# A change to a kernel

A Trainium2 kernel in Tile for eight cores. Each change is traced through the code before it is run; then its result is given, and at the end why.

## The inputs

From the reference program:

~~~python
kernel_name = 'mk_adaln_d1_jaxref_r8_816e53'
~~~

The reference program's inputs, by name, type and shape, before any split over the cores:

~~~text
L0_attn_x: bfloat16 [32, 256, 128]
L0_attn_W_q: bfloat16 [128, 1024]
L0_attn_W_k: bfloat16 [128, 1024]
L0_attn_W_v: bfloat16 [128, 1024]
L0_attn_W_gate: bfloat16 [128, 1024]
L0_attn_b_gate: bfloat16 [1024]
L0_attn_W_o: bfloat16 [1024, 128]
L0_ffn_shared_gate: bfloat16 [256, 128]
L0_ffn_shared_up: bfloat16 [256, 128]
L0_ffn_shared_down: bfloat16 [128, 256]
L0_ffn_gate_w: bfloat16 [8, 128, 256]
L0_ffn_up_w: bfloat16 [8, 128, 256]
L0_ffn_down_w: bfloat16 [8, 256, 128]
L0_ffn_router_w: bfloat16 [8, 128]
L0_ffn_routing_bias: bfloat16 [8]
L0_c: bfloat16 [32, 128]
L0_wmod: bfloat16 [128, 768]
~~~

## The kernel

This version passes the check below. Lines that stand in the diff are not repeated here, as marked.

~~~python
import contextlib
import concourse.bass as bass
from concourse import mybir
BF = mybir.dt.bfloat16
HF = mybir.dt.float16
F32 = mybir.dt.float32
F32R = mybir.dt.float32r
U32 = mybir.dt.uint32
ACT = mybir.ActivationFunctionType
OP = mybir.AluOpType
CORES = ("core_a", "core_b", "hbm")
def input_shard_spec():
    return {"L0_attn_x": (CORES, None, None), "L0_c": (CORES, None)}
def kernel(tc, ins, outs):
    nc = tc.nc
    out = outs[0]
    NB, T, D = 4, 256, 128
    NT = NB * 2
    NTOK = NB * T
    HP = 8
    NE = 9
    with contextlib.ExitStack() as ctx:
        const = ctx.enter_context(tc.sbuf_pool(name="const", bufs=1))
        work = ctx.enter_context(tc.sbuf_pool(name="work", bufs=2))
# ... lines 25 to 42 stand in the diff
        wo = load("wo", [128, HP, D], ins["L0_attn_W_o"].rearrange("(n p) d -> p n d", p=128), const)
        sg_n = load("sg_n", [128, 2, D], ins["L0_ffn_shared_gate"].rearrange("(n p) h -> p n h", p=128))
# ... lines 45 to 51 stand in the diff
        nc.sync.dma_start(out=uw[:, 0:8, :], in_=ins["L0_ffn_up_w"].rearrange("e h i -> h e i"))
        dw = const.tile([128, NE, 2, D], BF, name="dw")
# ... lines 54 to 63 stand in the diff
        ident4 = const.tile([NB, NB], F32, name="ident4")
        tri(ident4[:], NB, OP.is_equal)
        ident = const.tile([128, 128], HF, name="ident")
        tri(ident[:], 128, OP.is_equal)
        mask = const.tile([128, 2, 128], HF, name="mask")
        tri(mask[:, 0, :], 128, OP.is_ge)
        tri(mask[:, 1, :], 128, OP.is_ge)
        tneg = const.tile([128, 128], HF, name="tneg")
        nc.gpsimd.tensor_scalar(out=tneg[:], in0=mask[:, 0, :], scalar1=1.0, scalar2=None, op0=OP.subtract)
        identb = const.tile([128, 128], BF, name="identb")
# ... lines 74 to 94 stand in the diff
        qt = const.tile([128, HP, NTOK], F32R, name="qt")
        kt = const.tile([128, HP, NTOK], F32R, name="kt")
        modT = const.tile([128, 6, NB], F32, name="modT")
        ca1 = const.tile([128, NB], F32, name="ca1")
        cb1 = const.tile([128, NB], F32, name="cb1")
# ... lines 100 to 112 stand in the diff
                                 start=True, stop=True)
# ... lines 114 to 145 stand in the diff
                    nc.tensor.matmul(pa[:, i, :], lhsT=L[:, i, ch], rhs=(tneg[:] if i % 2 == 0 else mask[:, 0, :]),
                                     start=True, stop=True)
                eq = early.tile([128, NTOK], F32, name="eq", bufs=2)
# ... lines 149 to 176 stand in the diff
                    nc.tensor.transpose(pw[:, n * 128:(n + 1) * 128], src[:, n, :], identb[:])
                nc.scalar.copy(dst[:, 8, :], pw[:, 0:256])
            pw = small.tile([128, 1024], BF, name="pw", tag="small")
            for n in range(2):
                nc.tensor.transpose(pw[:, n * 128:(n + 1) * 128], sd_n[:, n * 128:(n + 1) * 128], identb[:])
            nc.tensor.transpose(pw[:, 256:264], rw_n[:], identb[0:8, 0:8])
            nc.scalar.copy(dw[:, 8, :, :], pw[:, 0:256].rearrange("p (n h) -> p n h", n=2))
# ... lines 184 to 245 stand in the diff
            nc.vector.reciprocal(rl[:], lg[:])
            probs = work.tile([128, 2, 8], F32, name="probs")
            nc.vector.tensor_tensor(out=probs[:], in0=sl[:], in1=rl[:], op=OP.mult)
            top = work.tile([128, 2, 8], F32, name="top")
# ... lines 250 to 274 stand in the diff
                nc.scalar.copy(wt[:], pwt[:].rearrange("p i t -> p (i t)"))
                wd = dram.tile([8, 256], HF, name=f"wd{b}")
# ... lines 277 to 329 stand in the diff
~~~

## The check

Each version is built for the chip and then run in the instruction-level simulator with its race detector on. The run must end, and the outputs must be finite and agree with the reference within bounds. A version can fail by a data race, a semaphore race, a deadlock, NaN or inf, wrong values, a read of memory that it has not written, or a refusal by the build. The simulator fills memory that was never written with NaN and refuses most reads of bytes that still belong to an earlier tile. Tile gives a tile its slot at its first write; tiles of one tag take their slots in the order in which the code first writes them, while other ready work may be reordered; a deadlock over slots is found when the kernel is built. The race detector takes semaphore waits and drains, with what follows from them, as order. Queue order serves between TensorE's matmuls and transposes, except in the row-tile case below; on another engine it does not order a compute instruction's write after an earlier compute instruction's read, whatever the distance. It also counts as data races, when nothing orders them, two engines on one PSUM bank and 32-partition quadrant, reads included; two matmuls from different row tiles of one tiling mode into one bank and quadrant; and two Pool instructions in which different Q7 cores both read or both write the same 16 partitions, the cores being counted from each operand's start partition. A wait on an engine's compute instruction covers its earlier compute instructions. Most reads of SBUF or PSUM bytes last written under another tensor's name are refused, padding included.

## Change 1, to the kernel above

~~~diff
--- before.py
+++ after.py
@@ -25,18 +25,20 @@
         early_ctx = ctx.enter_context(contextlib.ExitStack())
         early = early_ctx.enter_context(tc.sbuf_pool(name="early", bufs=1))
         dram = ctx.enter_context(tc.tile_pool(name="dram", bufs=1, space=bass.MemoryType.DRAM))
+        c_sb = const.tile([NB, D], BF, name="c_sb")
+        nc.scalar.dma_start(out=c_sb[:], in_=ins["L0_c"][:, :])
         x_sb = const.tile([128, NB, 2, D], BF, name="x_sb")
         nc.sync.dma_start(out=x_sb[:], in_=ins["L0_attn_x"].rearrange("b (p n) d -> p b n d", n=2))
-        c_sb = const.tile([NB, D], BF, name="c_sb")
-        nc.scalar.dma_start(out=c_sb[:], in_=ins["L0_c"][:, :])
         wmod = early.tile([128, 768], BF, name="wmod")
         nc.scalar.dma_start(out=wmod[:], in_=ins["L0_wmod"][:, :])
         def load(name, shape, src, pool=early):
             t = pool.tile(shape, BF, name=name)
             nc.sync.dma_start(out=t[:], in_=src)
             return t
+        bgz = early.tile([128, 1024], BF, name="bgz")
+        nc.gpsimd.memset(bgz[:], 0.0)
         wg = load("wg", [128, 1024], ins["L0_attn_W_gate"][:, :])
-        bg = load("bg", [1, 1024], ins["L0_attn_b_gate"].rearrange("(o f) -> o f", o=1))
+        nc.sync.dma_start(out=bgz[0:1, :], in_=ins["L0_attn_b_gate"].rearrange("(o f) -> o f", o=1))
         wv = load("wv", [128, 1024], ins["L0_attn_W_v"][:, :])
         wq = load("wq", [128, 1024], ins["L0_attn_W_q"][:, :])
         wk = load("wk", [128, 1024], ins["L0_attn_W_k"][:, :])
@@ -45,7 +47,8 @@
         su_n = load("su_n", [128, 2, D], ins["L0_ffn_shared_up"].rearrange("(n p) h -> p n h", p=128))
         sd_n = load("sd_n", [128, 256], ins["L0_ffn_shared_down"][:, :])
         rw_n = load("rw_n", [8, D], ins["L0_ffn_router_w"][:, :])
-        rb = load("rb", [1, 8], ins["L0_ffn_routing_bias"].rearrange("(o f) -> o f", o=1), const)
+        rb = const.tile([128, 8], BF, name="rb")
+        nc.sync.dma_start(out=rb[:], in_=ins["L0_ffn_routing_bias"].rearrange("(o f) -> o f", o=1).to_broadcast([128, 8]))
         gw = const.tile([128, NE, 256], BF, name="gw")
         nc.sync.dma_start(out=gw[:, 0:8, :], in_=ins["L0_ffn_gate_w"].rearrange("e h i -> h e i"))
         uw = const.tile([128, NE, 256], BF, name="uw")
@@ -54,10 +57,13 @@
         nc.sync.dma_start(out=dw[:, 0:8, :, :], in_=ins["L0_ffn_down_w"].rearrange("e (n p) h -> p e n h", p=128))
         ones_f = const.tile([128, 128], F32, name="ones_f")
         nc.vector.memset(ones_f[:], 1.0)
-        ones1 = const.tile([1, 128], HF, name="ones1")
-        nc.vector.memset(ones1[:], 1.0)
-        mhalf = const.tile([128, NT], F32, name="mhalf")
+        mhalf = const.tile([128, 4], F32, name="mhalf")
         nc.vector.memset(mhalf[:], -0.5)
+        warm = early.tile([128, 512], HF, name="warm")
+        nc.vector.memset(warm[:], 0.0)
+        row1 = const.tile([128, 128], HF, name="row1")
+        nc.vector.memset(row1[:], 0.0)
+        nc.vector.memset(row1[0:1, :], 1.0)
         def tri(t, n, op):
             nc.gpsimd.affine_select(out=t, in_=ones_f[0:n, 0:n], pattern=[[1, n]], compare_op=op, fill=0.0, base=0,
                                     channel_multiplier=-1)
@@ -74,21 +80,28 @@
         nc.gpsimd.tensor_copy(identb[:], ident[:])
         iota8 = const.tile([128, 8], F32, name="iota8")
         nc.gpsimd.iota(iota8[:], pattern=[[1, 8]], base=0, channel_multiplier=0, allow_small_or_imprecise_dtypes=True)
-        wmod32 = early.tile([128, 768], F32, name="wmod32")
-        nc.gpsimd.tensor_copy(wmod32[:, 0:256], wmod[:, 0:256])
-        nc.gpsimd.tensor_copy(wmod32[:, 256:768], wmod[:, 256:768])
-        def ln_stats(src, tag):
-            st = work.tile([128, 2, 6], F32, name="st" + tag)
-            mv = work.tile([128, 2, 2], F32, name="mv" + tag)
-            for i in range(2):
+        def ln(src, n, tag, act_slots):
+            st = work.tile([128, n, 6], F32, name="st" + tag)
+            mv = work.tile([128, n, 2], F32, name="mv" + tag)
+            for i in range(n):
                 nc.vector.bn_stats(out=st[:, i, :], in_=src(i))
-            for i in range(2):
+            for i in range(n):
                 nc.vector.bn_aggr(out=mv[:, i, :], in_=st[:, i, :])
-            var = work.tile([128, 2], F32, name="var" + tag)
+            rstd = work.tile([128, n], F32, name="rstd" + tag)
+            var = work.tile([128, n], F32, name="var" + tag)
             nc.vector.tensor_scalar(out=var[:], in0=mv[:, :, 1], scalar1=1e-5, scalar2=None, op0=OP.add)
-            rstd = work.tile([128, 2], F32, name="rstd" + tag)
-            nc.gpsimd.tensor_tensor(out=rstd[:], in0=var[:], in1=mhalf[:, 0:2], op=OP.pow)
-            return mv, rstd
+            nc.gpsimd.tensor_tensor(out=rstd[:], in0=var[:], in1=mhalf[:, 0:n], op=OP.pow)
+            xn = work.tile([128, n, D], HF, name="xn" + tag)
+            if act_slots:
+                nb = work.tile([128, n], F32, name="nb" + tag)
+                nc.vector.scalar_tensor_tensor(out=nb[:], in0=mv[:, :, 0], scalar=-1.0, in1=rstd[:], op0=OP.mult, op1=OP.mult)
+            for i in range(n):
+                if i in act_slots:
+                    nc.scalar.activation(xn[:, i, :], src(i), ACT.Identity, scale=rstd[:, i:i + 1], bias=nb[:, i:i + 1])
+                else:
+                    nc.vector.tensor_scalar(out=xn[:, i, :], in0=src(i), scalar1=mv[:, i, 0:1], scalar2=rstd[:, i:i + 1],
+                                            op0=OP.subtract, op1=OP.mult)
+            return xn
         hT = early.tile([128, NTOK], HF, name="hT")
         L = early.tile([128, NT, 1024], HF, name="L")
         v = const.tile([128, NT, 1024], HF, name="v")
@@ -100,13 +113,43 @@
         gab = const.tile([128, 2, NB, D], F32, name="gab")
         wog = const.tile([128, NB, HP, D], HF, name="wog")
         rwT = const.tile([128, 8], BF, name="rwT")
+        oTs = [const.tile([128, HP, 256], HF, name=f"oT{b}") for b in range(NB)]
+        def mask_all(dst, src):
+            nc.gpsimd.affine_select(out=dst, in_=src, pattern=[[0, 2], [0, 2], [1, 128]], compare_op=OP.is_ge, fill=0.0,
+                                    base=0, channel_multiplier=-1)
+        def scores(b, hp, dst):
+            t0 = b * 256
+            for h in range(2):
+                r = slice(h * 64, h * 64 + 64)
+                o3 = dst(h).rearrange("p (a f) -> p a f", a=3)
+                nc.tensor.matmul(o3[:, 0:3:2, :], lhsT=kt[r, hp, t0:t0 + 128], rhs=qt[r, hp, t0:t0 + 256], start=True, stop=True)
+                nc.tensor.matmul(o3[:, 1, :], lhsT=kt[r, hp, t0 + 128:t0 + 256], rhs=qt[r, hp, t0 + 128:t0 + 256],
+                                 start=True, stop=True)
+        def attend(b, hp, sc, po):
+            for h in range(2):
+                c0 = hp * 128 + h * 64
+                s3 = sc[:, h, :].rearrange("p (a f) -> p a f", a=3)
+                nc.tensor.matmul(po[h * 64:h * 64 + 64, :], lhsT=v[:, 2 * b, c0:c0 + 64], rhs=s3[:, 0:3:2, :],
+                                 start=True, stop=False)
+                nc.tensor.matmul(po[h * 64:h * 64 + 64, 128:256], lhsT=v[:, 2 * b + 1, c0:c0 + 64], rhs=s3[:, 1, :],
+                                 start=False, stop=True)
+        mask4 = mask[:].rearrange("p a t -> p (a t)")
         with tc.psum_pool(name="big", bufs=3) as big, tc.psum_pool(name="small", bufs=2) as small:
+            def spin(n):
+                for _ in range(n):
+                    pw_ = big.tile([128, 512], F32, name="pw_", tag="big")
+                    nc.tensor.matmul(pw_[:], lhsT=warm[:, 0:128], rhs=warm[:], start=True, stop=True)
             cs = const.tile([NB, D], F32, name="cs")
             nc.scalar.activation(cs[:], c_sb[:], ACT.Silu)
+            wmod32 = early.tile([128, 768], F32, name="wmod32")
+            nc.scalar.copy(wmod32[:, 0:256], wmod[:, 0:256])
+            nc.scalar.copy(wmod32[:, 256:768], wmod[:, 256:768])
+            spin(6)
             pct = small.tile([128, 512], F32, name="pct", tag="small")
             nc.tensor.transpose(pct[:, 0:NB], cs[:], ident4[:])
             csT = const.tile([128, NB], F32, name="csT")
             nc.vector.tensor_copy(csT[:], pct[:, 0:NB])
+            spin(4)
             pmod = small.tile([128, 512], F32, name="pmod", tag="small")
             for j in range(6):
                 nc.tensor.matmul(pmod[:, j * NB:(j + 1) * NB], lhsT=wmod32[:, j * 128:(j + 1) * 128], rhs=csT[:],
@@ -114,32 +157,47 @@
             nc.vector.tensor_copy(modT[:], pmod[:, 0:24].rearrange("p (j b) -> p j b", j=6))
             nc.vector.tensor_scalar(out=ca1[:], in0=modT[:, 1, :], scalar1=1.0, scalar2=None, op0=OP.add)
             nc.vector.tensor_scalar(out=cb1[:], in0=modT[:, 4, :], scalar1=1.0, scalar2=None, op0=OP.add)
-            for b in range(NB):
-                mv, rstd = ln_stats(lambda i: x_sb[:, b, i, :], "a")
-                xn = work.tile([128, 2, D], HF, name="xn")
-                for i in range(2):
-                    eng = nc.vector if i == 0 else nc.gpsimd
-                    eng.tensor_scalar(out=xn[:, i, :], in0=x_sb[:, b, i, :], scalar1=mv[:, i, 0:1], scalar2=rstd[:, i:i + 1],
-                                      op0=OP.subtract, op1=OP.mult)
-                pt = small.tile([128, 2, 128], HF, name="pt", tag="small")
-                for i in range(2):
-                    nc.tensor.transpose(pt[:, i, :], xn[:, i, :], ident[:])
-                nc.vector.tensor_scalar(out=hT[:, b * 256:(b + 1) * 256].rearrange("d (p i) -> d i p", i=2), in0=pt[:],
-                                        scalar1=ca1[:, b:b + 1], scalar2=modT[:, 0, b:b + 1], op0=OP.mult, op1=OP.add)
+            for bp in range(2):
+                xn = ln(lambda i: x_sb[:, bp * 2 + i // 2, i % 2, :], 4, "a", (1, 3))
+                for j in range(2):
+                    b = bp * 2 + j
+                    spin(3)
+                    pt = small.tile([128, 2, 128], HF, name="pt", tag="small")
+                    for i in range(2):
+                        nc.tensor.transpose(pt[:, i, :], xn[:, j * 2 + i, :], ident[:])
+                    nc.scalar.activation(hT[:, b * 256:(b + 1) * 256].rearrange("d (p i) -> d i p", i=2), pt[:], ACT.Identity,
+                                         scale=ca1[:, b:b + 1], bias=modT[:, 0, b:b + 1])
             for i in range(NT):
                 pz = big.tile([128, 1024], F32, name="pz", tag="big")
                 lhs = hT[:, i * 128:(i + 1) * 128]
                 for n in range(2):
                     cols = slice(n * 512, (n + 1) * 512)
                     nc.tensor.matmul(pz[:, cols], lhsT=lhs, rhs=wg[:, cols], start=True, stop=False)
-                    nc.tensor.matmul(pz[:, cols], lhsT=ones1[:], rhs=bg[:, cols], start=False, stop=True)
+                for n in range(2):
+                    cols = slice(n * 512, (n + 1) * 512)
+                    nc.tensor.matmul(pz[:, cols], lhsT=row1[:], rhs=bgz[:, cols], start=False, stop=True)
                 nc.scalar.activation(L[:, i, :], pz[:], ACT.Softplus, scale=-1.0)
                 pv = big.tile([128, 1024], F32, name="pv", tag="big")
                 for n in range(2):
                     cols = slice(n * 512, (n + 1) * 512)
                     nc.tensor.matmul(pv[:, cols], lhsT=lhs, rhs=wv[:, cols], start=True, stop=True)
                 nc.vector.tensor_copy(v[:, i, :], pv[:])
-            for hp in range(HP):
+            pg = small.tile([128, 512], F32, name="pg", tag="small")
+            for gi, j in ((0, 2), (1, 5)):
+                nc.tensor.matmul(pg[0:NB, gi * 128:(gi + 1) * 128], lhsT=csT[:], rhs=wmod32[:, j * 128:(j + 1) * 128],
+                                 start=True, stop=True)
+            gs = early.tile([NB, 256], F32, name="gs")
+            nc.vector.tensor_copy(gs[:], pg[0:NB, 0:256])
+            hs = early.tile([NB, 256], F32, name="hs")
+            nc.gpsimd.tensor_scalar(out=hs[:], in0=gs[:], scalar1=0.0, scalar2=0.5, op0=OP.is_ge, op1=OP.subtract)
+            mag = early.tile([NB, 256], F32, name="mag")
+            nc.gpsimd.tensor_tensor(out=mag[:], in0=gs[:], in1=hs[:], op=OP.mult)
+            nc.gpsimd.tensor_scalar(out=mag[:], in0=mag[:], scalar1=4.0, scalar2=0.5, op0=OP.mult, op1=OP.max)
+            nc.gpsimd.tensor_tensor(out=mag[:], in0=mag[:], in1=hs[:], op=OP.mult)
+            gd = dram.tile([2, NB, D], F32, name="gd")
+            nc.sync.dma_start(out=gd[:].rearrange("g b d -> b g d"), in_=mag[:].rearrange("b (g d) -> b g d", g=2))
+            nc.sync.dma_start(out=gab[:], in_=gd[:].unsqueeze(0).to_broadcast([128, 2, NB, D]))
+            def decay(hp):
                 ch = slice(hp * 128, (hp + 1) * 128)
                 pa = big.tile([128, NT, 128], F32, name="pa", tag="big")
                 for i in range(NT):
@@ -149,28 +207,58 @@
                 nc.scalar.activation(eq[:], pa[:].rearrange("p i t -> p (i t)"), ACT.Exp, scale=-1.0)
                 ek = early.tile([128, NTOK], F32, name="ek", bufs=2)
                 nc.scalar.activation(ek[:], pa[:].rearrange("p i t -> p (i t)"), ACT.Exp)
+                return eq, ek
+            def qk(hp, eq, ek):
+                ch = slice(hp * 128, (hp + 1) * 128)
                 for w_, e_, dst in ((wq, eq, qt), (wk, ek, kt)):
                     pq = big.tile([128, 1024], F32, name="pq", tag="big")
                     for n in range(2):
                         cols = slice(n * 512, (n + 1) * 512)
                         nc.tensor.matmul(pq[:, cols], lhsT=w_[:, ch], rhs=hT[:, cols], start=True, stop=True)
                     nc.vector.tensor_tensor(out=dst[:, hp, :], in0=pq[:], in1=e_[:], op=OP.mult)
-            for gi, j in ((0, 2), (1, 5)):
-                pg = small.tile([128, 512], F32, name="pg", tag="small")
-                for b in range(NB):
-                    nc.tensor.matmul(pg[:, b * 128:(b + 1) * 128], lhsT=csT[:, b:b + 1].to_broadcast([128, 128]),
-                                     rhs=wmod32[:, j * 128:(j + 1) * 128], start=True, stop=True)
-                gs = early.tile([128, 512], F32, name="gs")
-                nc.scalar.copy(gs[:], pg[:])
-                hs = early.tile([128, 512], F32, name="hs")
-                nc.gpsimd.tensor_scalar(out=hs[:], in0=gs[:], scalar1=0.0, scalar2=0.5, op0=OP.is_ge, op1=OP.subtract)
-                mag = early.tile([128, 512], F32, name="mag")
-                nc.gpsimd.tensor_tensor(out=mag[:], in0=gs[:], in1=hs[:], op=OP.mult)
-                nc.gpsimd.tensor_scalar(out=mag[:], in0=mag[:], scalar1=4.0, scalar2=0.5, op0=OP.mult, op1=OP.max)
-                nc.gpsimd.tensor_tensor(out=gab[:, gi].rearrange("p b d -> p (b d)"), in0=mag[:], in1=hs[:], op=OP.mult)
-            for b in range(NB):
-                nc.gpsimd.tensor_tensor(out=wog[:, b], in0=wo[:], in1=gab[:, 0, b, :].unsqueeze(1).to_broadcast([128, HP, D]),
-                                        op=OP.mult)
+            def early_scores(hp):
+                out_ = []
+                for b in range(2):
+                    ps = big.tile([128, 2, 512], F32, name="ps", tag="big")
+                    scores(b, hp, lambda h: ps[:, h, 0:384])
+                    sc = early.tile([128, 2, 384], HF, name="sce", bufs=4)
+                    if b == 1 and hp % 2 == 0:
+                        sf = early.tile([128, 2, 256], F32, name="sf", bufs=2)
+                        nc.scalar.copy(sf[:], ps[:, :, 0:256])
+                        nc.scalar.copy(sc[:, :, 256:384], ps[:, :, 256:384])
+                        mask_all(sc[:, :, 0:256].rearrange("p h (a t) -> p h a t", a=2), sf[:].rearrange("p h (a t) -> p h a t", a=2))
+                    else:
+                        nc.vector.tensor_tensor(out=sc[:, :, 0:256], in0=ps[:, :, 0:256],
+                                                in1=mask4.unsqueeze(1).to_broadcast([128, 2, 256]), op=OP.mult)
+                        nc.scalar.copy(sc[:, :, 256:384], ps[:, :, 256:384])
+                    out_.append(sc)
+                return out_
+            def early_attend(hp, scs):
+                po = small.tile([128, 2, 256], F32, name="po", tag="small")
+                for b in range(2):
+                    attend(b, hp, scs[b], po[:, b, :])
+                for b in range(2):
+                    nc.scalar.copy(oTs[b][:, hp, :], po[:, b, :])
+            E = {0: decay(0)}
+            E[1] = decay(1)
+            qk(0, *E[0])
+            S = {}
+            for hp in range(1, HP + 2):
+                if hp <= HP:
+                    S[hp - 1] = early_scores(hp - 1)
+                if hp >= 2:
+                    early_attend(hp - 2, S[hp - 2])
+                if hp + 1 < HP:
+                    E[hp + 1] = decay(hp + 1)
+                if hp < HP:
+                    qk(hp, *E[hp])
+                if hp == 1:
+                    for b in range(NB):
+                        nc.gpsimd.tensor_tensor(out=wog[:, b], in0=wo[:],
+                                                in1=gab[:, 0, b, :].unsqueeze(1).to_broadcast([128, HP, D]), op=OP.mult)
+                if hp == HP - 1:
+                    dummy = work.tile([1, 1], F32, name="dummy")
+                    nc.scalar.activation(dummy[:], ones_f[0:1, 0:1], ACT.Silu)
             for src, dst in ((sg_n, gw), (su_n, uw)):
                 pw = small.tile([128, 1024], BF, name="pw", tag="small")
                 for n in range(2):
@@ -184,62 +272,53 @@
             nc.scalar.copy(rwT[:], pw[:, 256:264])
         early_ctx.close()
         late = ctx.enter_context(tc.sbuf_pool(name="late", bufs=2, reuse_waits="tile"))
-        two = ctx.enter_context(tc.psum_pool(name="two", bufs=3, reuse_waits="tile"))
+        pA = ctx.enter_context(tc.psum_pool(name="pA", bufs=5, reuse_waits="tile"))
         one = ctx.enter_context(tc.psum_pool(name="one", bufs=1, reuse_waits="tile"))
-        def attention(b):
-            t0 = b * 256
-            oT = late.tile([128, HP, 256], HF, name="oT")
-            for hq in range(HP // 2):
-                po = one.tile([128, 2, 256], F32, name="po", tag="sm")
-                for hi in range(2):
-                    hp = hq * 2 + hi
-                    ps = two.tile([128, 2, 512], F32, name="ps", tag="two")
-                    for h in range(2):
-                        r = slice(h * 64, h * 64 + 64)
-                        o3 = ps[:, h, 0:384].rearrange("p (a f) -> p a f", a=3)
-                        nc.tensor.matmul(o3[:, 0:3:2, :], lhsT=kt[r, hp, t0:t0 + 128], rhs=qt[r, hp, t0:t0 + 256],
-                                         start=True, stop=True)
-                        nc.tensor.matmul(o3[:, 1, :], lhsT=kt[r, hp, t0 + 128:t0 + 256],
-                                         rhs=qt[r, hp, t0 + 128:t0 + 256], start=True, stop=True)
-                    sc = late.tile([128, 2, 384], HF, name="sc", bufs=4)
-                    nc.vector.tensor_tensor(out=sc[:, :, 0:256], in0=ps[:, :, 0:256],
-                                            in1=mask[:].rearrange("p a t -> p (a t)").unsqueeze(1).to_broadcast([128, 2, 256]), op=OP.mult)
-                    nc.scalar.copy(sc[:, :, 256:384], ps[:, :, 256:384])
-                    for h in range(2):
-                        c0 = hp * 128 + h * 64
-                        s3 = sc[:, h, :].rearrange("p (a f) -> p a f", a=3)
-                        nc.tensor.matmul(po[h * 64:h * 64 + 64, hi, :], lhsT=v[:, 2 * b, c0:c0 + 64], rhs=s3[:, 0:3:2, :],
-                                         start=True, stop=False)
-                        nc.tensor.matmul(po[h * 64:h * 64 + 64, hi, 128:256], lhsT=v[:, 2 * b + 1, c0:c0 + 64],
-                                         rhs=s3[:, 1, :], start=False, stop=True)
-                nc.scalar.copy(oT[:, hq * 2:hq * 2 + 2, :], po[:])
-            py = one.tile([128, 2, 128], F32, name="py", tag="sm")
+        def late_scores(b, hq):
+            res = []
+            for hi in range(2):
+                hp = hq * 2 + hi
+                ps = [pA.tile([128, 512], F32, name="ps", tag="A") for h in range(2)]
+                scores(b, hp, lambda h: ps[h][:, 0:384])
+                sc = late.tile([128, 2, 384], HF, name="sc", bufs=4)
+                for h in range(2):
+                    nc.vector.tensor_tensor(out=sc[:, h, 0:256], in0=ps[h][:, 0:256], in1=mask4, op=OP.mult)
+                    nc.scalar.copy(sc[:, h, 256:384], ps[h][:, 256:384])
+                res.append(sc)
+            return res
+        def late_attend(b, hq, scs):
+            po = one.tile([128, 2, 256], F32, name="po", tag="po")
+            for hi in range(2):
+                attend(b, hq * 2 + hi, scs[hi], po[:, hi, :])
+            nc.scalar.copy(oTs[b][:, hq * 2:hq * 2 + 2, :], po[:])
+        X2, H2T, H2W, PR, WT = {}, {}, {}, {}, {}
+        def chain0(b):
+            py = one.tile([128, 2, 128], F32, name="py", tag="misc")
             for i in range(2):
                 nc.tensor.matmul(py[:, i, :], lhsT=identb[:], rhs=x_sb[:, b, i, :], start=True, stop=False)
                 for hp in range(HP):
-                    nc.tensor.matmul(py[:, i, :], lhsT=oT[:, hp, :].rearrange("c (p i) -> c i p", i=2)[:, i, :],
+                    nc.tensor.matmul(py[:, i, :], lhsT=oTs[b][:, hp, :].rearrange("c (p i) -> c i p", i=2)[:, i, :],
                                      rhs=wog[:, b, hp, :], start=False, stop=(hp == HP - 1))
             x2 = work.tile([128, 2, D], F32, name="x2", bufs=NB)
             nc.scalar.copy(x2[:], py[:])
-            mv, rstd = ln_stats(lambda i: x2[:, i, :], "b")
-            xn2 = work.tile([128, 2, D], HF, name="xn2")
-            for i in range(2):
-                nc.gpsimd.tensor_scalar(out=xn2[:, i, :], in0=x2[:, i, :], scalar1=mv[:, i, 0:1], scalar2=rstd[:, i:i + 1],
-                                        op0=OP.subtract, op1=OP.mult)
-            pt = one.tile([128, 2, 128], HF, name="pt2", tag="sm")
+            X2[b] = x2
+            return ln(lambda i: x2[:, i, :], 2, "b", ())
+        def chain1(b, xn2):
+            pt = one.tile([128, 2, 128], HF, name="pt2", tag="misc")
             for i in range(2):
                 nc.tensor.transpose(pt[:, i, :], xn2[:, i, :], ident[:])
             h2T = work.tile([128, 256], HF, name="h2T")
             nc.scalar.activation(h2T[:], pt[:].rearrange("p i t -> p (i t)"), ACT.Identity, scale=cb1[:, b:b + 1],
                                  bias=modT[:, 3, b:b + 1])
-            pr = one.tile([128, 2, 8], F32, name="pr", tag="sm")
-            for i in range(2):
-                nc.tensor.matmul(pr[:, i, :], lhsT=h2T[:, i * 128:(i + 1) * 128], rhs=rwT[:], start=True, stop=False)
-                nc.tensor.matmul(pr[:, i, :], lhsT=ones1[:], rhs=rb[:], start=False, stop=True)
-            z0 = work.tile([128, 2, 8], F32, name="z0")
-            nc.vector.tensor_scalar(out=z0[:], in0=pr[:], scalar1=0.0, scalar2=1e-20, op0=OP.is_equal, op1=OP.mult)
+            H2T[b] = h2T
+        def chain2(b):
+            h2T = H2T[b]
+            pr = one.tile([128, 2, 8], F32, name="pr", tag="misc")
+            for i in range(2):
+                nc.tensor.matmul(pr[:, i, :], lhsT=h2T[:, i * 128:(i + 1) * 128], rhs=rwT[:], start=True, stop=True)
             lg = work.tile([128, 2, 8], F32, name="lg")
-            nc.vector.tensor_tensor(out=lg[:], in0=pr[:], in1=z0[:], op=OP.add)
+            nc.vector.tensor_tensor(out=lg[:], in0=pr[:], in1=rb[:].unsqueeze(1).to_broadcast([128, 2, 8]), op=OP.add)
+            nc.vector.tensor_scalar(out=lg[:], in0=lg[:], scalar1=1e-30, scalar2=None, op0=OP.add)
             sl = work.tile([128, 2, 8], F32, name="sl")
             nc.scalar.activation(sl[:], lg[:], ACT.Silu)
             rl = work.tile([128, 2, 8], F32, name="rl")
@@ -250,25 +329,31 @@
             idx = work.tile([128, 2, 8], U32, name="idx")
             for i in range(2):
                 nc.vector.max(out=top[:, i, :], in_=probs[:, i, :])
+            for i in range(2):
                 nc.vector.max_index(out=idx[:, i, :], in_max=top[:, i, :], in_values=probs[:, i, :])
-            idf = work.tile([128, 2, 2], F32, name="idf")
-            nc.vector.tensor_copy(idf[:], idx[:, :, 0:2])
             ssum = work.tile([128, 2], F32, name="ssum")
             nc.vector.tensor_tensor(out=ssum[:], in0=top[:, :, 0], in1=top[:, :, 1], op=OP.add)
             rs = work.tile([128, 2], F32, name="rs")
             nc.vector.reciprocal(rs[:], ssum[:])
+            idf = work.tile([128, 2, 2], F32, name="idf")
+            nc.vector.tensor_copy(idf[:], idx[:, :, 0:2])
             s2 = work.tile([128, 2, 2], F32, name="s2")
             nc.vector.tensor_tensor(out=s2[:], in0=top[:, :, 0:2], in1=rs[:].unsqueeze(2).to_broadcast([128, 2, 2]), op=OP.mult)
-            wr = work.tile([128, 2, 2, 8], F32, name="wr")
-            for i in range(2):
-                for j in range(2):
-                    nc.gpsimd.tensor_scalar(out=wr[:, j, i, :], in0=iota8[:], scalar1=idf[:, i, j:j + 1],
-                                            scalar2=s2[:, i, j:j + 1], op0=OP.is_equal, op1=OP.mult)
+            wr = work.tile([128, 4, 8], F32, name="wr")
+            nc.vector.tensor_tensor(out=wr[:], in0=iota8[:].unsqueeze(1).to_broadcast([128, 4, 8]),
+                                    in1=idf[:].rearrange("p i j -> p (i j)").unsqueeze(2).to_broadcast([128, 4, 8]), op=OP.is_equal)
+            nc.vector.tensor_tensor(out=wr[:], in0=wr[:],
+                                    in1=s2[:].rearrange("p i j -> p (i j)").unsqueeze(2).to_broadcast([128, 4, 8]), op=OP.mult)
             wtok = work.tile([128, 2, 8], HF, name="wtok")
-            nc.gpsimd.tensor_tensor(out=wtok[:], in0=wr[:, 0], in1=wr[:, 1], op=OP.add)
+            w4 = wr[:].rearrange("p (i j) e -> p i j e", j=2)
+            nc.vector.tensor_tensor(out=wtok[:], in0=w4[:, :, 0, :], in1=w4[:, :, 1, :], op=OP.add)
+            WT[b] = wtok
+        def chain3(b, fast):
+            wtok, h2T = WT[b], H2T[b]
             h2w = late.tile([128, 8, 256], HF, name="h2w")
-            if b < NB - 1:
-                pwt = one.tile([8, 2, 128], HF, name="pwt", tag="sm")
+            H2W[b] = h2w
+            if not fast:
+                pwt = one.tile([8, 2, 128], HF, name="pwt", tag="misc")
                 for i in range(2):
                     nc.tensor.transpose(pwt[:, i, :], wtok[:, i, :], ident[:])
                 wt = work.tile([8, 256], HF, name="wt")
@@ -277,53 +362,110 @@
                 nc.sync.dma_start(out=wd[:], in_=wt[:])
                 wb = late.tile([128, 8, 256], HF, name="wb")
                 nc.sync.dma_start(out=wb[:], in_=wd[:].unsqueeze(0).to_broadcast([128, 8, 256]))
-                nc.gpsimd.tensor_tensor(out=h2w[:], in0=wb[:], in1=h2T[:].unsqueeze(1).to_broadcast([128, 8, 256]), op=OP.mult)
+                for eh in range(2):
+                    es = slice(eh * 4, eh * 4 + 4)
+                    nc.gpsimd.tensor_tensor(out=h2w[:, es, :], in0=wb[:, es, :],
+                                            in1=h2T[:].unsqueeze(1).to_broadcast([128, 4, 256]), op=OP.mult)
             else:
-                for eh in range(2):
-                    pwb = two.tile([128, 4, 256], F32, name="pwb", tag="two")
-                    for e in range(4):
+                for eh in range(4):
+                    pwb = pA.tile([128, 2, 256], F32, name="pwb", tag="A")
+                    for e in range(2):
                         for i in range(2):
                             nc.tensor.matmul(pwb[:, e, i * 128:(i + 1) * 128],
-                                             lhsT=wtok[:, i, eh * 4 + e:eh * 4 + e + 1].to_broadcast([128, 128]),
+                                             lhsT=wtok[:, i, eh * 2 + e:eh * 2 + e + 1].to_broadcast([128, 128]),
                                              rhs=ident[:], start=True, stop=True)
-                    nc.vector.tensor_tensor(out=h2w[:, eh * 4:eh * 4 + 4, :], in0=pwb[:],
-                                            in1=h2T[:].unsqueeze(1).to_broadcast([128, 4, 256]), op=OP.mult)
-            return x2, h2T, h2w
-        def ffn(b, x2, h2T, h2w):
-            pd = one.tile([128, 2, 128], F32, name="pd", tag="pd")
-            order = [8, 0, 1, 2, 3, 4, 5, 6, 7]
-            for n_, e in enumerate(order):
-                pgu = two.tile([128, 2, 2, 256], F32, name="pgu", tag="two")
-                usrc = h2T[:] if e == 8 else h2w[:, e, :]
+                    nc.vector.tensor_tensor(out=h2w[:, eh * 2:eh * 2 + 2, :], in0=pwb[:],
+                                            in1=h2T[:].unsqueeze(1).to_broadcast([128, 2, 256]), op=OP.mult)
+        PD = {}
+        def gateup(b, e, n_):
+            h2T = H2T[b]
+            usrc = h2T[:] if e == 8 else H2W[b][:, e, :]
+            pg = pA.tile([128, 2, 256], F32, name="pg", tag="A")
+            for n in range(2):
+                nc.tensor.matmul(pg[:, n, :], lhsT=gw[:, e, n * 128:(n + 1) * 128], rhs=h2T[:], start=True, stop=True)
+            sg = late.tile([128, 2, 256], HF, name="sg", bufs=4)
+            nc.scalar.activation(sg[:], pg[:], ACT.Silu)
+            pu = pA.tile([128, 2, 256], F32, name="pu", tag="A")
+            for n in range(2):
+                nc.tensor.matmul(pu[:, n, :], lhsT=uw[:, e, n * 128:(n + 1) * 128], rhs=usrc, start=True, stop=True)
+            gu = late.tile([128, 2, 256], HF, name="gu", bufs=4)
+            if b >= 2 and e in (1, 4, 7):
+                ub = late.tile([128, 2, 256], HF, name="ub", bufs=2)
+                nc.scalar.copy(ub[:], pu[:])
+                nc.vector.tensor_tensor(out=gu[:], in0=ub[:], in1=sg[:], op=OP.mult)
+            else:
+                nc.vector.tensor_tensor(out=gu[:], in0=pu[:], in1=sg[:], op=OP.mult)
+            return gu
+        def down(b, e, gu, n_):
+            if n_ == 0:
+                PD[b] = one.tile([128, 2, 128], F32, name="pd", tag="pd")
+            pd = PD[b]
+            for i in range(2):
                 for n in range(2):
-                    nc.tensor.matmul(pgu[:, 0, n, :], lhsT=gw[:, e, n * 128:(n + 1) * 128], rhs=h2T[:], start=True, stop=True)
-                for n in range(2):
-                    nc.tensor.matmul(pgu[:, 1, n, :], lhsT=uw[:, e, n * 128:(n + 1) * 128], rhs=usrc, start=True, stop=True)
-                sg = late.tile([128, 2, 256], HF, name="sg", bufs=4)
-                nc.scalar.activation(sg[:], pgu[:, 0], ACT.Silu)
-                gu = late.tile([128, 2, 256], HF, name="gu", bufs=4)
-                nc.vector.tensor_tensor(out=gu[:], in0=pgu[:, 1], in1=sg[:], op=OP.mult)
-                for i in range(2):
-                    for n in range(2):
-                        nc.tensor.matmul(pd[:, i, :], lhsT=gu[:, n, i * 128:(i + 1) * 128], rhs=dw[:, e, n, :],
-                                         start=(n_ == 0 and n == 0 and i == 0), stop=(n_ == 8 and n == 1 and i == 1),
-                                         skip_group_check=True)
-            gy2 = work.tile([128, 2, 128], F32, name="gy2")
-            nc.vector.tensor_tensor(out=gy2[:], in0=pd[:], in1=gab[:, 1, b, :].unsqueeze(1).to_broadcast([128, 2, 128]),
+                    nc.tensor.matmul(pd[:, i, :], lhsT=gu[:, n, i * 128:(i + 1) * 128], rhs=dw[:, e, n, :],
+                                     start=(n_ == 0 and n == 0 and i == 0), stop=(n_ == 8 and n == 1 and i == 1),
+                                     skip_group_check=True)
+        ov = out.rearrange("(r b) (q n) d -> b q r (n d)", r=8, n=2)
+        def finish(b):
+            gy2 = work.tile([128, 2, 128], F32, name="gy2", bufs=1)
+            nc.vector.tensor_tensor(out=gy2[:], in0=PD[b][:], in1=gab[:, 1, b, :].unsqueeze(1).to_broadcast([128, 2, 128]),
                                     op=OP.mult)
             y = work.tile([128, 2, D], BF, name="y", bufs=NB)
-            nc.gpsimd.tensor_tensor(out=y[:], in0=gy2[:], in1=x2[:], op=OP.add)
+            eng = nc.vector if b == NB - 1 else nc.gpsimd
+            eng.tensor_tensor(out=y[:], in0=gy2[:], in1=X2[b][:], op=OP.add)
             ev = late.tile([128, 8, 2 * D], BF, name="ev", bufs=NB)
             with tc.collective(replica_groups=[list(range(8))], shared_outs=[ev[:]], sems=1) as cc:
                 (recv,) = cc.sems
                 inc = cc.remote_dma_broadcast_einops(ev[:], y[:].rearrange("p i d -> p (i d)"), remote_sem=recv,
                                                      repeat="R p f -> S p R f")
                 cc.wait_inc(recv, inc, acquire=[ev[:]])
-            ov = out.rearrange("(r b) (q n) d -> b q r (n d)", r=8, n=2)
             nc.sync.dma_start(out=ov[b], in_=ev[:])
-        st = {}
-        for b in range(NB + 1):
-            if b < NB:
-                st[b] = attention(b)
-            if b > 0:
-                ffn(b - 1, *st[b - 1])
+        ORDER = [8, 0, 1, 2, 3, 4, 5, 6, 7]
+        sidework = {}
+        SC, XN = {}, {}
+        def att_a(b, hq):
+            def f():
+                SC[b, hq] = late_scores(b, hq)
+            return f
+        def att_b(b, hq):
+            return lambda: late_attend(b, hq, SC[b, hq])
+        def c0(b):
+            def f():
+                XN[b] = chain0(b)
+            return f
+        def c1(b):
+            return lambda: chain1(b, XN[b])
+        def c2(b):
+            return lambda: chain2(b)
+        def c3(b, fast=False):
+            return lambda: chain3(b, fast)
+        c0(0)()
+        att_a(2, 0)()
+        c1(0)()
+        c2(0)()
+        gu8 = gateup(0, 8, 0)
+        att_a(2, 1)()
+        att_b(2, 0)()
+        c0(1)()
+        c3(0, True)()
+        side = {
+            0: {0: [c1(1)], 1: [att_a(2, 2), att_b(2, 1)], 2: [c2(1)], 3: [c3(1)], 4: [att_a(2, 3), att_b(2, 2)],
+                6: [att_a(3, 0), att_b(2, 3)], 8: [c0(2)]},
+            1: {0: [att_a(3, 1), att_b(3, 0)], 1: [c1(2)], 2: [c2(2)], 3: [att_a(3, 2), att_b(3, 1)], 4: [c3(2)],
+                5: [att_a(3, 3), att_b(3, 2)], 7: [att_b(3, 3)], 8: [c0(3)]},
+            2: {0: [c1(3)], 1: [c2(3)], 2: [c3(3)]},
+            3: {},
+        }
+        pend = None
+        for b in range(NB):
+            for n_, e in enumerate(ORDER):
+                gu = gu8 if (b == 0 and n_ == 0) else gateup(b, e, n_)
+                if pend is not None:
+                    down(*pend)
+                    if pend[3] == 8:
+                        finish(pend[0])
+                pend = (b, e, gu, n_)
+                for f in side[b].get(n_, ()):
+                    f()
+        down(*pend)
+        finish(NB - 1)
~~~

### Trace

1. Hunks in order.
- Loads: `c_sb` is loaded first. `bgz` [128,1024] (memset, then DMA into row 0) replaces `bg`. `rb` becomes [128,8] by a broadcast DMA.
- Constants: `ones1` goes; `warm`, `row1` and a narrower `mhalf` come.
- `ln` replaces `ln_stats`. `oTs`, `mask_all`, `scores`, `attend` and `spin` are added.
- The gate values go through DRAM tile `gd`.
- Attention for b=0,1 moves into the early phase; b=2,3 run as side work.
- PSUM in the late phase becomes `pA` (5) plus tags `po`, `misc`, `pd`.
- The FFN splits into `gateup`, `down` and `finish`.

2. Does the bias matmul read unwritten rows? `nc.gpsimd.memset(bgz[:], 0.0)` covers all 128 rows before the row 0 DMA. `row1` is zeroed and then `row1[0:1, :]` set to 1.0. The product is 1·bias plus zeros, so the value is unchanged. In `pz` (4 KiB, two banks) n=0 is bank 0 and n=1 is bank 1. Starting both before accumulating both therefore clears nothing that is still open.

3. `spin` writes `pw_`, which nothing reads. `warm` is memset in full first. All these matmuls use K=128, and the next users of the slots, `pz` and `pv`, are also K=128 TensorE writes. Queue order serves there. Each `start=True` of a later tile overwrites the old data.

4. `ln` with n=4: `mhalf[:, 0:n]` needs 4 columns and has 4. Trips bp=0 and bp=1 reach x_sb[:,0..3]. `nb = -mean*rstd` is written before the activation on slots 1 and 3, giving x·rstd − mean·rstd. VectorE fills slots 0 and 2. In the late phase act_slots is `()`, so `nb` is never touched.

5. Gates: `pg[0:NB, ...]` gets lhsT [128,4], rhs [128,128], out [4,128]. The second `start=True` clears bits, not the finished data. `mag` ends with the old formula. `gd` [2,4,128] is written in full as b,g,d and read as a broadcast [128,2,4,128], with a tracked dependency through one DRAM tile. `wog` at hp==1 follows it in the code. All Pool operands here start at partition 0, so core numbering agrees.

6. Early pipeline.
- Trip hp=1: scores(0) after qk(0), decay(2), qk(1). The two `eq` slots hold E[1] and E[2], since E[0] is spent.
- Trip hp=4: scores(3), attend(2), decay(5), qk(4). `sce` holds S[2] and S[3], which is 4 tiles of 4, before attend frees two.
- Trip hp=8: scores(7), attend(6); trip hp=9: attend(7).

Nothing holds a `big` slot while asking for a fourth. Banks: 3·2+2=8.

7. Are row tiles mixed in one bank? In `scores`, h=0 uses rows 0–63 and h=1 rows 64–127. Early, `ps[:, h, 0:384]` lies in bank h of a [128,2,512] F32 tile. Late, each h has its own `pA` tile. A rotated slot is reused only after the copies out of it, which waited for its matmuls. So no two row tiles meet in one bank unordered.

8. `attend`: h selects output partitions 0–63 or 64–127, distinct quadrants. Per b and h it is start over 256 columns, then accumulate into 128:256. The b=1 start clears b=0's bits only after that group has closed, which agrees with the Trainium skill's PSUM page: `first_mm` clears bits and not data. VectorE and ScalarE both read one `ps`; Tile serializes same-bank pairs of two different engines within a tile.

9. Mask branch: score columns 0:256 are both diagonal blocks and 256:384 the full block. `mask_all` keeps t−p ≥ 0 for both blocks, like `tri(mask..., OP.is_ge)`. Its input `sf` and output `sc` are in SBUF, so Pool touches no PSUM. The pattern counts 2,2,128 match the 4-D views, within a 4-D operand.

10. Does SBUF fit? Bytes per partition, padded to 32:
- const: loads and small constants 20352; `v` 16384; `qt`+`kt` 65536; modT/ca1/cb1 160; `gab` 4096; `wog` 8192; rwT 32; `oTs` 16384; cs/csT 544. Sum 131680.
- early: wmod 1536, bgz 2048, four weights 8192, shared and router loads 1792, warm 1024, wmod32 3072, hT 2048, L 16384, gs/hs/mag 3072, eq+ek 16384, sce 6144, sf 4096. Sum 65792.
- work: ln "a" 2496, ln "b" 1344, dummy 64, x2 4096, h2T 1024, router small tiles 1344, wt 1024, gy2 1024, y 2048. Sum 14464.

The total is 211936. The skill's SBUF page gives 224 KiB minus 16 KiB of scratch, about 208 KiB, leaving about 900 bytes. It fits narrowly. Late: h2w 8192, wb 8192, sc 6144, sg 4096, gu 4096, ub 2048, ev 16384, together 49152, under early's 65792.

11. Do the four `oTs` share one slot in a bufs=1 pool? `load` also makes many simultaneously live tiles through one variable with distinct names in a bufs=1 pool, so the name gives the tag, and `name=f"oT{b}"` keeps them apart.

12. Late slots. PSUM: 5+1+1+1=8 banks.
- `sc` goes 2, 4, 2, then 4 and 2 alternately; att_b(3,3) empties it.
- `oTs[2]` is complete at b=0 n=6, before c0(2) at n=8. `oTs[3]` is complete at b=1 n=7, before c0(3) at n=8.
- `h2T` has two slots: b=2's is first written at b=1 n=1, after gateup(0,7); b=3's at b=2 n=0, after gateup(1,7).
- `h2w` and `wtok` follow the same order.
- `pd`: finish(b) comes at n_=0 of b+1, and down(b+1,…,0) at n_=1. One bank suffices.

13. FFN values: `gu8` is down's n_=0 with `start`. i=1's first matmul finds cleared bits and overwrites. Order 8,0..7 and the final `down(*pend)` give all nine experts. `ub` only moves PSUM to SBUF.

14. Router: pr+rb+1e-30 keeps an exact zero away from the reciprocal. 1e-30 gives silu 0.5e-30 times 1e30, which is 0.5. `wr` rows (i j) match idf and s2; `w4` sums over j. The bias joins once.

15. Collectives: each `ev` has its own slot of 4, and the `wait_inc` and acquire lines are unchanged. For b=3 only the engine of `y` changes.

16. No fault was followed to a failure. The riskiest new accesses are the SBUF total, closed by 211936 against about 212,800 with `gy2` at `bufs=1`, and the 4-D `affine_select`, closed by matching views in SBUF. The forecast is that the version would pass, with residual doubt on the build's space limit.

Verdict before the run: it passes the check (chance of passing: 83 in 100).

### Result

The version passed the check.

## Why change 1 passed

A near version produced NaN or inf:

~~~text
concourse.bass_interp.WorkerFailure: Worker process crashed during simulation: 1 (exit code 1), 2 (exit code 1), 3 (exit code 1), 4 (exit code 1), 5 (exit code 1), 6 (exit code 1), 7 (exit code 1), 8 (exit code 1)
Worker 1 raised bass_rust.NonfiniteError: sce_445 has 16207 nonfinite elements, 24.72991943359375%
(The other workers' errors are in this exception's `raised`, and on stderr.)
~~~

From that version to this one:

~~~diff
--- before.py
+++ after.py
@@ -56,5 +56,5 @@
         dw = const.tile([128, NE, 2, D], BF, name="dw")
         nc.sync.dma_start(out=dw[:, 0:8, :, :], in_=ins["L0_ffn_down_w"].rearrange("e (n p) h -> p e n h", p=128))
-        ones_f = const.tile([128, 512], F32, name="ones_f")
+        ones_f = const.tile([128, 128], F32, name="ones_f")
         nc.vector.memset(ones_f[:], 1.0)
         mhalf = const.tile([128, 4], F32, name="mhalf")
@@ -115,6 +115,6 @@
         rwT = const.tile([128, 8], BF, name="rwT")
         oTs = [const.tile([128, HP, 256], HF, name=f"oT{b}") for b in range(NB)]
-        def mask_all(sc):
-            nc.gpsimd.affine_select(out=sc, in_=sc, pattern=[[0, sc.shape[1]], [0, 2], [1, 128]], compare_op=OP.is_ge, fill=0.0,
+        def mask_all(dst, src):
+            nc.gpsimd.affine_select(out=dst, in_=src, pattern=[[0, 2], [0, 2], [1, 128]], compare_op=OP.is_ge, fill=0.0,
                                     base=0, channel_multiplier=-1)
         def scores(b, hp, dst):
@@ -224,6 +224,8 @@
                     sc = early.tile([128, 2, 384], HF, name="sce", bufs=4)
                     if b == 1 and hp % 2 == 0:
-                        nc.scalar.copy(sc[:], ps[:, :, 0:384])
-                        mask_all(sc[:, :, 0:256].rearrange("p h (a t) -> p h a t", a=2))
+                        sf = early.tile([128, 2, 256], F32, name="sf", bufs=2)
+                        nc.scalar.copy(sf[:], ps[:, :, 0:256])
+                        nc.scalar.copy(sc[:, :, 256:384], ps[:, :, 256:384])
+                        mask_all(sc[:, :, 0:256].rearrange("p h (a t) -> p h a t", a=2), sf[:].rearrange("p h (a t) -> p h a t", a=2))
                     else:
                         nc.vector.tensor_tensor(out=sc[:, :, 0:256], in0=ps[:, :, 0:256],
@@ -406,5 +408,5 @@
         ov = out.rearrange("(r b) (q n) d -> b q r (n d)", r=8, n=2)
         def finish(b):
-            gy2 = work.tile([128, 2, 128], F32, name="gy2")
+            gy2 = work.tile([128, 2, 128], F32, name="gy2", bufs=1)
             nc.vector.tensor_tensor(out=gy2[:], in0=PD[b][:], in1=gab[:, 1, b, :].unsqueeze(1).to_broadcast([128, 2, 128]),
                                     op=OP.mult)
~~~

The fragile place is the b=1, even-`hp` branch of `early_scores`, where Pool masks instead of VectorE. Entries with key after query are discarded, but they carry the product of `eq = exp(-pa)` and `ek = exp(pa)` in the direction that grows. They fit fp32; many exceed fp16's largest finite value, 65504.

The line that keeps it right is `nc.scalar.copy(sf[:], ps[:, :, 0:256])`, with `sf` F32. `mask_all` then puts 0.0 in the discarded half while writing fp16 `sc`. The kept block 256:384 goes straight to fp16, and the VectorE branch multiplies fp32 PSUM by the mask before its fp16 output.

The near version ran `nc.scalar.copy(sc[:], ps[:, :, 0:384])` first and masked `sc` in place. Its message names `sce`: 16207 at 24.7299% means 65536 elements, or 128·2·256. That is the view given to `mask_all`, not the copy's 98304, so the check likely fired on the mask's operand. The discarded half holds 4·8128 = 32512 entries, enough for all 16207.

The rule, select before narrowing, comes from the code's dtypes and the message. A chip run of the near version is not run; the fill might remove the infinities there.

The trace in hindsight. The forecast was right, but its reasons miss the main risk. Step 9 came nearest: it recounted the blocks, the 2,2,128 pattern and the SBUF operands, yet did not ask whether unmasked scores fit fp16, which is why `sf` is F32. Step 16 names the `affine_select` as a risky access but closes it "by matching views in SBUF"; matching views would not have stopped the near version, whose view also matched.

One step is inexact: step 13 says that `ub` "only moves PSUM to SBUF", but `ub` is HF, so `nc.scalar.copy(ub[:], pu[:])` also narrows fp32 to fp16 before the product; the pass shows that this does no harm here. Recounted: step 10's 131680 + 65792 + 14464 = 211936 against about 212,800 leaves about 900 bytes; step 12's eight banks, `sc` slots and `h2T` order hold; step 14's 0.5 holds. The pass settles step 16's doubt about space.

To carry over. When masking moves to another engine by way of an SBUF copy, check the dtype of the copy against the range of the entries about to be discarded, as well as the range of the kept ones. Here the select had to come before the narrowing to fp16.
